# A change to a kernel

A Trainium2 kernel in raw Bass. Each change is traced through the code before it is run; then its result is given, and at the end why.

## The inputs

The reference program's inputs, by name, type and shape:

~~~text
x: float32 [4, 512, 512]
ctx_2048: float32 [4, 512, 512]
mask_Bx1xS2_ff0: float32 [4, 1, 512]
L0_attn_W_in: float32 [512, 1536]
L0_attn_b_in: float32 [1536]
L0_attn_W_out: float32 [512, 512]
L0_attn_b_out: float32 [512]
L0_attn_gamma: float32 [512]
L0_attn_beta: float32 [512]
L0_ffn_W_q: float32 [512, 128]
L0_ffn_keys: float32 [2, 64, 64]
L0_ffn_down_embed: float32 [1024, 512]
L0_ffn_up_embed: float32 [1024, 512]
L0_ffn_gate_w: float32 [512, 2048]
L0_ffn_up_w: float32 [512, 2048]
L0_ffn_down_w: float32 [2048, 512]
~~~

## The kernel

This version passes the check below. Parts that the changes do not touch are left out, as marked.

~~~python
from contextlib import ExitStack
import numpy as np
import concourse.bass as bass
from concourse import mybir
F32 = mybir.dt.float32
F32R = mybir.dt.float32r
BF16 = mybir.dt.bfloat16
I32 = mybir.dt.int32
U32 = mybir.dt.uint32
ALU = mybir.AluOpType
ACT = mybir.ActivationFunctionType
AX = mybir.AxisListType
P = 128
B, S, D = 4, 512, 512
KC = D // P
NT = B * S // P
TB = S // P
ROT = D // 2
F = 2048
GF = 256
GC = GF // P
NG = F // GF
NE, NK, TOPK, DQ = 1024, 64, 8, 64
LN_EPS = 1e-5
FP8_MAX, AMAX_EPS = 448.0, 1e-12
FP8_MIN_NORMAL = 2.0 ** -6
ROUND_TO_4_BITS = 1.5 * 2.0 ** 20
# ... lines 28 to 33 stand in the diff
    c = np.zeros((P, C_ALL), np.float32)
    c[:, C_ID:C_ID + P] = np.eye(P)
# ... lines 36 to 44 left out
    for t in range(TB):
        pos = (256 * (t // 2) + 2 * np.arange(P) + t % 2).astype(np.float32)
# ... lines 47 to 50 left out
class Steps:
    def __init__(self, eng, sem):
        self.eng, self.sem, self.base, self.n = eng, sem, 0, 0
    def did(self, instruction):
        instruction.then_inc(self.sem, 1)
        self.n += 1
        return self.n
    def wait(self, n=None):
        self.eng.wait_ge(self.sem, self.base + (self.n if n is None else n))
def decoder_layer(nc, x, ctx, mask, w_in, b_in, w_out, b_out, gamma, beta, w_q, keys, down_embed, up_embed,
                  gate_w, up_w, down_w, consts, out):
    x2_dram = nc.dram_tensor("x2_dram", (P, NT * D), F32, kind="Internal").ap()
    table_dram = nc.dram_tensor("table_dram", (NE, 2 * D), F32, kind="Internal").ap()
# ... lines 64 to 69 left out
    gate_v = gate_w.rearrange("(c p) f -> p c f", p=P)
    up_v = up_w.rearrange("(c p) f -> p c f", p=P)
    down_v = down_w.rearrange("(g c p) n -> p g c n", c=GC, p=P)
    with ExitStack() as whole:
        def sem(name):
            return whole.enter_context(nc.semaphore(name))
        def keep(name, shape, dt):
            return whole.enter_context(nc.sbuf_tensor(name, shape, dt))
        gu = [whole.enter_context(nc.psum_tensor(f"gu{i}", [P, 512], F32)) for i in range(4)]
        ob = [whole.enter_context(nc.psum_tensor(f"ob{i}", [P, 512], F32)) for i in range(4)]
# ... lines 80 to 83 left out
        neg_half = keep("neg_half", [P, 8], F32)
        ones_row = keep("ones_row", [1, P], F32)
        stat6 = keep("stat6", [P, TB, 6], F32)
# ... lines 87 to 90 left out
        var2 = keep("var2", [P, TB], F32)
        rstd2 = keep("rstd2", [P, TB], F32)
# ... lines 93 to 99 left out
        s_const, ident_in = sem("s_const"), sem("ident_in")
        s_pool_const = sem("s_pool_const")
        s_steps = sem("s_steps")
        s_psteps = sem("s_psteps")
        table_in = sem("table_in")
        x1t_mm = sem("x1t_mm")
        first_steps = []
        with ExitStack() as first:
            def sb(name, shape, dt):
                return first.enter_context(nc.sbuf_tensor(name, shape, dt))
# ... lines 110 to 137 left out
            carrier = sb("carrier", [1, 1], F32)
            amul = sb("amul", [P, KC], F32)
            x_in = [sem(f"x_in{b}") for b in range(B)]
            w_raw = [sem(f"w_raw{c}") for c in range(KC)]
            wo_raw = sem("wo_raw")
            vec_in = sem("vec_in")
            c_in = sem("c_in")
            w_hi_done, w_lo_done, wo_hi_done, wo_lo_done = (sem(n) for n in ("w_hi_done", "w_lo_done", "wo_hi_done", "wo_lo_done"))
            half_done, bet_ready, bias_mm, bias_done = sem("half_done"), sem("bet_ready"), sem("bias_mm"), sem("bias_done")
# ... lines 147 to 157 left out
            def tile(j):
                return xall[:, bass.ds(j * D, D)]
            @block.sync
            def _(sp):
# ... lines 162 to 203 left out
            def _(pool):
# ... lines 205 to 255 left out
            def _(act):
                def high_w(c):
                    act.wait_ge(w_raw[c], 16)
                    nc.scalar.activation(w_hi[:, c, :], stage[c % 2][:, 0:3 * D], ACT.Copy, scale=gam[:, c:c + 1]).then_inc(w_hi_done, 1)
# ... lines 260 to 320 left out
            def _(dve):
# ... lines 322 to 386 left out
                def normalise(b, i, later):
                    j = TB * b + i
                    if later or i >= 2:
                        dve.wait_ge(xt_mm, j - 1)
                    nc.vector.tensor_scalar(xhat[:, i % 2], tile(j), mv[:, bass.ds(j, 1), 0], rstd[:, bass.ds(j, 1)], ALU.subtract, ALU.mult).then_inc(xhat_done, 1)
# ... lines 392 to 507 left out
            def _(pe):
                def three(dst, lhs_hi, lhs_lo, rhs_hi, rhs_lo, start, stop):
                    nc.tensor.matmul(dst, lhs_hi, rhs_hi, start=start, stop=False)
                    nc.tensor.matmul(dst, lhs_hi, rhs_lo, start=False, stop=False)
                    return nc.tensor.matmul(dst, lhs_lo, rhs_hi, start=False, stop=stop)
# ... lines 513 to 618 left out
        with ExitStack() as second:
            def sb(name, shape, dt):
                return second.enter_context(nc.sbuf_tensor(name, shape, dt))
            x2_hi = sb("x2_hi", [P, KC, NT * P], F32R)
            x2_lo = sb("x2_lo", [P, KC, NT * P], F32R)
            gate_s = [[sb(f"gate_{h}{s}", [P, KC, GF], F32R) for h in ("hi", "lo")] for s in range(2)]
            up_s = [[sb(f"up_{h}{s}", [P, KC, GF], F32R) for h in ("hi", "lo")] for s in range(2)]
            down_s = [[sb(f"down_{h}{s}", [P, GC, D], F32R) for h in ("hi", "lo")] for s in range(2)]
            wq_s = [down_s[1][h][:, 0, :].rearrange("p (c n) -> p c n", c=KC) for h in range(2)]
            w_stage = [sb(f"w_stage{i}", [P, KC * GF], F32) for i in range(2)]
            mid = [sb(f"mid{c}", [P, 512], F32) for c in range(GC)]
            h_hi = sb("h_hi", [P, GC, 512], F32R)
            h_lo = sb("h_lo", [P, GC, 512], F32R)
# ... lines 632 to 638 stand in the diff
            route_i = sb("route_i", [P, TB, 2, TOPK], U32)
            best = sb("best", [P, NT, TOPK], F32)
            pick = sb("pick", [P, NT, TOPK], F32)
            prob = sb("prob", [P, NT, TOPK + 1], F32)
            pick_i = sb("pick_i", [P, NT, TOPK], I32)
            row_i = [sb(f"row_i{i}", [P, TOPK], I32) for i in range(2)]
            denom = sb("denom", [P, NT], F32)
# ... lines 646 to 651 stand in the diff
            mask_row = scratch[:, 6 * D:7 * D]
            ctx_f32 = ctx_q[:].bitcast(F32)
            qT = ctx_f32[:, 0:NT * P]
            routing = ctx_f32[:, NT * P:2 * NT * P].rearrange("p (b k s h n) -> p b k s h n", b=B, k=2, s=2, h=2)
            pairs = scratch[:, 0:TB * NK].rearrange("p (t a b) -> p t a b", t=TB, a=TOPK)
            chosen = scratch[:, TB * NK:2 * TB * NK].rearrange("p (t a b) -> p t a b", t=TB, a=TOPK)
            at_u = scratch[:, 2 * TB * NK:2 * TB * NK + 3 * TB * TOPK].bitcast(U32).rearrange("p (w t a) -> p w t a", w=3, t=TB)
# ... lines 659 to 664 stand in the diff
            whi_done, wlo_done = sem("whi_done"), sem("wlo_done")
            gate_mm, up_mm, silu_done, mid_done, hhi_done, hlo_done, down_mm, acc_done = (
# ... lines 667 to 701 stand in the diff
                    sp.dma_start(mask_row, mask[b, 0].partition_broadcast(P)).then_inc(mask_in, 16)
# ... lines 703 to 712 stand in the diff
                sp.wait_ge(key_zero, 1)
                for half in range(2):
                    for s in range(2):
                        sp.dma_start(key_sb[half * DQ:(half + 1) * DQ, s, half], keys[s]).then_inc(key_in, 16)
                sp.wait_ge(table_in, 32)
                sp.dma_start(last_row[:], table_dram[NE - 1].partition_broadcast(P)).then_inc(row_in, 16)
# ... lines 719 to 725 left out
                load(5, 1, 1)
                load_mask(3)
                store_x2(2)
                load(6, 1, 2)
# ... lines 730 to 754 stand in the diff
                        j = TB * b + 2 * k
                        sp.dma_start(out_tiles[b, k], xall[:, j * D:(j + 2) * D]).then_inc(stored, 16)
                sp.wait_ge(stored, 16 * 2 * B)
            def parts(g_set, r):
                return (gate_s[g_set], up_s[g_set], down_s[g_set], wq_s)[r]
            def flat(ap, r):
# ... lines 761 to 768 stand in the diff
                own.base, own.n = 0, (TB + 1) * (B - 1) + TB
                def low_w(m, g_set, r, slot):
                    pool.wait_ge(whi_done, m + 1)
                    hi, lo = parts(g_set, r)
# ... lines 773 to 779 stand in the diff
                        pool.wait_ge(x1t_mm, TB * b + i + 1)
                        nc.gpsimd.tensor_tensor(tile(TB * b + i), tile(TB * b + i), mask_row, ALU.add).then_inc(xm_done, 1)
                def power(b):
                    pool.wait_ge(v3_ready, b + 1)
# ... lines 784 to 801 stand in the diff
                low_w(1, 0, 1, 1)
                power(0)
                low_w(2, 0, 2, 0)
                low_w(3, 0, 3, 1)
# ... lines 806 to 815 left out
                for n in range(TB, BODY):
                    low_h(n, 0)
                    low_h(n, 1)
                    if n > TB:
                        r = n - TB - 1
                        low_w(load_index(2, r), 0, r, load_index(2, r) % 2)
# ... lines 822 to 859 stand in the diff
                        act.wait_ge(down_mm, TB * TB * (g - 1))
                    else:
# ... lines 862 to 869 stand in the diff
                        act.wait_ge(x1t_mm, j + 1)
                        if j >= TB:
                            act.wait_ge(q_done, j - TB + 1)
                        nc.scalar.activation(y_q[i], gu[i][:], ACT.Copy, scale=scale_x[:, 0:1]).then_inc(y_done, 1)
                def high_x2(b):
                    for i in range(TB):
# ... lines 876 to 896 stand in the diff
                high_w(2, 0, 0, 2, 0)
                high_w(3, 0, 0, 3, 1)
# ... lines 899 to 906 stand in the diff
                high_x2(3)
                for b in range(B):
                    act.wait_ge(query_mm, b + 1)
                    nc.scalar.activation(qT[:, b * S:(b + 1) * S].rearrange("p (k m o) -> p k o m", k=2, o=2), gu[b][:].rearrange("p (k o m) -> p k o m", k=2, o=2),
                                         ACT.Copy).then_inc(query_out, 1)
                high_w(6, 1, 1, 2, 0)
                unit(3, 0)
                unit(3, 1)
                for b in range(B):
                    act.wait_ge(route_mm, b + 1)
                    nc.scalar.activation(routing[:, b].rearrange("p k s h n -> p (k s h n)"), gu[b][:], ACT.Copy).then_inc(route_out, 1)
# ... lines 918 to 925 stand in the diff
                        high_w(load_index(2, r), 2, 0, r, load_index(2, r) % 2)
                act.wait_ge(soft_in, 1)
# ... lines 928 to 946 stand in the diff
                own.base, own.n = 0, first_steps[0]
                def quantise(b, tiles):
                    for i in tiles:
# ... lines 950 to 957 left out
                        own.wait()
                        own.did(nc.vector.tensor_scalar(m, m, FP8_MIN_NORMAL, ROUND_TO_4_BITS, ALU.max, ALU.mult))
                        own.wait()
                        own.did(nc.vector.tensor_tensor(y, y, m, ALU.add))
                        own.wait()
                        nc.vector.tensor_tensor(x_q[:, i].rearrange("p c n -> p (c n)"), y, m, ALU.subtract).then_inc(q_done, 1)
                def residual(b, tiles):
                    for i in tiles:
# ... lines 966 to 968 left out
                        nc.vector.scalar_tensor_tensor(tile(j), ob[i][:], unscale[:], tile(j), ALU.mult, ALU.add).then_inc(z2_done, 1)
                        dve.wait_ge(z2_done, j + 1)
                        own.did(nc.vector.bn_stats(stat6[:, i], tile(j)))
                def variance(ready):
                    own.wait()
                    for i in range(TB):
                        own.did(nc.vector.bn_aggr(mv2[:, i], stat6[:, i]))
                    own.wait()
                    nc.vector.tensor_scalar(var2[:], mv2[:, :, 1], LN_EPS, None, ALU.add).then_inc(ready, 1)
                def norm_stats(src, ready):
                    for i in range(TB):
                        own.did(nc.vector.bn_stats(stat6[:, i], src(i)))
                    variance(ready)
                def normalise(b, have, done):
                    dve.wait_ge(have, b + 1)
                    for i in range(TB):
                        nc.vector.tensor_scalar(tile(TB * b + i), tile(TB * b + i), mv2[:, i, 0:1], rstd2[:, i:i + 1], ALU.subtract, ALU.mult).then_inc(done, 1)
                def low_x2(b):
                    for i in range(TB):
                        j = TB * b + i
                        dve.wait_ge(h2_done, j + 1)
                        nc.vector.tensor_tensor(x2_lo[:, :, j * P:(j + 1) * P], gu[i][:].rearrange("p (c t) -> p c t", c=KC), x2_hi[:, :, j * P:(j + 1) * P].bitcast(F32), ALU.subtract).then_inc(l2_done, 1)
                def middle(n, c):
                    dve.wait_ge(silu_done, GC * n + c + 1)
                    dve.wait_ge(up_mm, GC * n + c + 1)
                    nc.vector.tensor_tensor(mid[c][:], gu[2 * c + 1][:], mid[c][:], ALU.mult).then_inc(mid_done, 1)
                def accumulate(n, tb, first=False):
                    if first:
                        dve.wait_ge(x2_out[tb], 16)
                    else:
                        own.wait()
                    for i in range(TB):
                        dve.wait_ge(down_mm, TB * n + i + 1)
                        nc.vector.tensor_tensor(tile(TB * tb + i), ob[i][:], tile(TB * tb + i), ALU.add).then_inc(acc_done, 1)
                def route(g):
                    ts = slice(TB * g, TB * g + TB)
# ... lines 1005 to 1008 left out
                    own.wait()
# ... lines 1010 to 1014 left out
                    own.wait()
                    for t in range(TB):
                        own.did(nc.vector.max(best[:, TB * g + t], pairs[:, t].rearrange("p a b -> p (a b)")))
                    own.wait()
                    for t in range(TB):
                        own.did(nc.vector.max_index(at_u[:, 0, t], best[:, TB * g + t], pairs[:, t].rearrange("p a b -> p (a b)")))
                    own.wait()
                    own.did(nc.vector.tensor_scalar(at_u[:, 1], at_u[:, 0], 3, None, ALU.logical_shift_right))
                    own.did(nc.vector.tensor_scalar(at_u[:, 2], at_u[:, 0], TOPK - 1, None, ALU.bitwise_and))
                    own.wait()
# ... lines 1025 to 1028 left out
                    own.wait()
                    wide = [P, TB, TOPK, TOPK]
                    for s in range(2):
                        own.did(nc.vector.tensor_tensor(chosen, at_f[:, s].unsqueeze(3).broadcast_to(wide), iota8[:].unsqueeze(1).unsqueeze(1).broadcast_to(wide), ALU.is_equal))
                        own.wait()
                        own.did(nc.vector.tensor_tensor(chosen, chosen, sel_f[:, s].unsqueeze(2).broadcast_to(wide), ALU.mult))
                        own.wait()
                        own.did(nc.vector.tensor_reduce(sel_f[:, 2 + s], chosen, AX.X, ALU.add))
                        own.wait()
                    own.did(nc.vector.scalar_tensor_tensor(pick[:, ts], sel_f[:, 2], float(NK), sel_f[:, 3], ALU.mult, ALU.add))
# ... lines 1039 to 1046 stand in the diff
                    dve.wait_ge(exp_done, 1)
                    own.did(nc.vector.tensor_reduce(denom[:], prob[:, :, 0:TOPK], AX.X, ALU.add))
                    own.wait()
                    own.did(nc.vector.reciprocal(denom[:], denom[:]))
                    own.did(nc.vector.tensor_scalar(pick[:], pick[:], float(NE), None, ALU.is_lt))
                    own.wait()
                    own.did(nc.vector.tensor_tensor(prob[:, :, 0:TOPK], prob[:, :, 0:TOPK], denom[:].unsqueeze(2).broadcast_to([P, NT, TOPK]), ALU.mult))
                    own.wait()
                    own.did(nc.vector.tensor_tensor(best[:], prob[:, :, 0:TOPK], pick[:], ALU.mult))
                    own.wait()
                    own.did(nc.vector.tensor_tensor(prob[:, :, 0:TOPK], prob[:, :, 0:TOPK], best[:], ALU.subtract))
                    own.wait()
# ... lines 1059 to 1093 stand in the diff
                    if i + 2 < TB:
                        quantise(0, (i + 2,))
                variance(v3_ready)
# ... lines 1097 to 1105 left out
                for n in range(1, TB - 1):
# ... lines 1107 to 1114 left out
                    normalise(n + 1, r3_ready, x2_done)
                low_x2(3)
                accumulate(2, 2, True)
                middle(3, 0)
# ... lines 1119 to 1166 stand in the diff
                    nc.tensor.matmul(dst, lhs[0], rhs[0], start=start, stop=False)
                    nc.tensor.matmul(dst, lhs[0], rhs[1], start=False, stop=False)
                    return nc.tensor.matmul(dst, lhs[1], rhs[0], start=False, stop=stop)
# ... lines 1170 to 1185 left out
                def gate_up(n, g_set, tb, c, w_loads):
                    cols = slice(tb * S, (tb + 1) * S)
                    fs = slice(c * P, (c + 1) * P)
                    if w_loads is not None:
                        pe.wait_ge(wlo_done, w_loads - 1)
                    for k in range(KC):
                        last = three(gu[2 * c][:], [w[:, k, fs] for w in gate_s[g_set]], (x2_hi[:, k, cols], x2_lo[:, k, cols]), k == 0, k == KC - 1)
                    last.then_inc(gate_mm, 1)
                    if w_loads is not None:
                        pe.wait_ge(wlo_done, w_loads)
                    for k in range(KC):
                        last = three(gu[2 * c + 1][:], [w[:, k, fs] for w in up_s[g_set]], (x2_hi[:, k, cols], x2_lo[:, k, cols]), k == 0, k == KC - 1)
                    last.then_inc(up_mm, 1)
                def down(n, g_set, w_loads, free):
                    pe.wait_ge(hlo_done, GC * n + GC)
                    if w_loads is not None:
                        pe.wait_ge(wlo_done, w_loads)
                    for i in range(TB):
# ... lines 1204 to 1210 stand in the diff
                def freed_pair(count, base):
                    return lambda i: pe.wait_ge(count, base + i // 2 + 1)
# ... lines 1213 to 1241 left out
                for b in range(B):
                    pe.wait_ge(mid_done, 3 * GC + b // 2 + 1)
                    for k in range(2):
                        for s in range(2):
                            at = s * (NT * P // 2) + (2 * b + k) * P
# ... lines 1247 to 1284 stand in the diff
    import numpy as _np
# ... lines 1286 to 1300 left out
~~~

## The check

Each version is built for the chip and then run in the instruction-level simulator with its race detector on. The run must end, and the outputs must be finite and agree with the reference within bounds. A version can fail by a data race, a semaphore race, a deadlock, NaN or inf, wrong values, a read of memory that it has not written, or a refusal by the build. The simulator fills memory that was never written with NaN and refuses most reads of bytes that still belong to an earlier tile.

## Change 1, to the kernel above

~~~diff
--- before.py
+++ after.py
@@ -28,6 +28,8 @@
 EXPONENT_BITS = 0x7F800000
 RING = 8
 BODY = 8
+UNITS = NG * TB
+EXPERT_UNITS = (BODY, UNITS - 2)
 C_ID, C_MIX, C_IOTA, C_TRIG = 0, P, 4 * P, 4 * P + TOPK
 C_ALL = C_TRIG + TB * 2 * P
 def shape_constants():
@@ -632,7 +634,6 @@
             scratch = sb("scratch", [P, 4 * 2 * D], F32)
             x2_tok = [sb(f"x2_tok{i}", [P, D], F32) for i in range(2)]
             last_row = sb("last_row", [P, 2 * D], F32)
-            carrier = sb("carrier2", [1, TOPK], F32)
             junk2 = sb("junk2", [P, D], BF16)
             key_sb = sb("key_sb", [P, 2, 2, NK], F32)
             route8 = sb("route8", [P, TB, 2, TOPK], F32)
@@ -646,6 +647,10 @@
             dots = sb("dots", [P, 2, TOPK + 1], F32)
             gates = sb("gates", [P, 2, TOPK + 1], F32)
             coef = sb("coef", [P, 2, TOPK + 1], F32)
+            stat6b = sb("stat6b", [P, 2, TB, 6], F32)
+            mv3 = sb("mv3", [P, 2, TB, 2], F32)
+            var3 = sb("var3", [P, 2, TB], F32)
+            rstd3 = sb("rstd3", [P, 2, TB], F32)
             y_q = [scratch[:, i * D:(i + 1) * D] for i in range(TB)]
             m_q = scratch[:, 7 * D:8 * D]
             x_q = scratch[:, 4 * D:6 * D].bitcast(BF16).rearrange("p (t c n) -> p t c n", t=TB, c=KC)
@@ -659,6 +664,9 @@
             at_f = scratch[:, 3 * TB * NK:3 * TB * NK + 2 * TB * TOPK].rearrange("p (w t a) -> p w t a", w=2, t=TB)
             sel_f = scratch[:, 4 * TB * NK:4 * TB * NK + 4 * TB * TOPK].rearrange("p (w t a) -> p w t a", w=4, t=TB)
             rows = [ctx_f32[:, k * 2 * D:(k + 1) * 2 * D] for k in range(4)] + [scratch[:, k * 2 * D:(k + 1) * 2 * D] for k in range(4)]
+            h_end = [part[:].rearrange("p c n -> p (c n)").rearrange("p (c n) -> p c n", c=GC) for part in gate_s[NG % 2]]
+            def h_of(n):
+                return h_end if n == UNITS - 1 else (h_hi, h_lo)
             mask_in, w_in_s, key_in, x2_out, row_in, x2_in = sem("mask_in"), [sem("w_in0"), sem("w_in1")], sem("key_in"), [sem(f"x2_out{b}") for b in range(B)], sem("row_in"), [sem("x2_in0"), sem("x2_in1")]
             y_done, q_done, xm_done, cross_mm, z2_done, v3_ready, r3_ready, x2_done, x2t_mm, h2_done, l2_done = (
                 sem(n) for n in ("y_done", "q_done", "xm_done", "cross_mm", "z2_done", "v3_ready", "r3_ready", "x2_done", "x2t_mm", "h2_done", "l2_done"))
@@ -667,35 +675,37 @@
                 sem(n) for n in ("gate_mm", "up_mm", "silu_done", "mid_done", "hhi_done", "hlo_done", "down_mm", "acc_done"))
             query_mm, query_out, route_mm, route_out, soft_in, exp_done = (sem(n) for n in ("query_mm", "query_out", "route_mm", "route_out", "soft_in", "exp_done"))
             idx_ready, row_got, dot_done, gate_done, coef_done, pick_done = sem("idx_ready"), [sem(f"row_got{k}") for k in range(TOPK)], sem("dot_done"), sem("gate_done"), sem("coef_done"), sem("pick_done")
-            key_zero, rows_clear, carried = sem("key_zero"), sem("rows_clear"), sem("carried")
+            key_zero, rows_clear = sem("key_zero"), sem("rows_clear")
             var_out, rstd_out, y_out, stored = sem("var_out"), sem("rstd_out"), sem("y_out"), sem("stored")
             block = second.enter_context(nc.Block())
             def tile(j):
                 return xall[:, bass.ds(j * D, D)]
             def load_index(g, r):
-                return 3 * g + r + 1 if not isinstance(g, int) or g else r
-            LOOP_TILES, LAST_TILES, LAST_UNITS = 6, NT - 2 * 6, 6
-            def slots(tiles, n):
-                order = [(t, k) for t in range(tiles) for k in range(TOPK + 1)]
-                return [order[len(order) * s // n:len(order) * (s + 1) // n] for s in range(n)]
-            LOOP_SLOTS = slots(LOOP_TILES, GC * BODY)
-            LAST_SLOTS = slots(LAST_TILES, GC * LAST_UNITS) + [[]] * (GC * (BODY - LAST_UNITS))
+                return 3 * g + r + 1 if g else r
+            PICKS = [(t, k) for t in range(NT) for k in range(TOPK + 1)]
+            N_SLOTS = 3 * (EXPERT_UNITS[1] - EXPERT_UNITS[0])
+            def dots_before(n, s):
+                slot = 3 * (n - EXPERT_UNITS[0]) + s
+                return len(PICKS) * min(max(slot, 0), N_SLOTS) // N_SLOTS
+            def sums_before(n, s):
+                done = dots_before(n, s)
+                return done if done == len(PICKS) else max(done - 1, 0)
+            def next_slot(n, s):
+                return (n, s + 1) if s < 2 else (n + 1, 0)
             ROWS_EARLY, ROWS_LATE = (0, 1, 6, 7), (2, 3, 4, 5)
             @block.sync
             def _(sp):
-                loads = [0]
                 def load(m, g, r):
-                    if not isinstance(m, int) or m >= 2:
+                    if m >= 2:
                         sp.wait_ge(whi_done, m - 1)
                         sp.wait_ge(wlo_done, m - 1)
-                    half, done = w_stage[loads[0] % 2], w_in_s[loads[0] % 2]
-                    loads[0] += 1
+                    half, done = w_stage[m % 2], w_in_s[m % 2]
                     if r == 3:
                         sp.dma_start(half[:, 0:KC * P].rearrange("p (c n) -> p c n", c=KC), w_q_v).then_inc(done, 16)
                     elif r == 2:
-                        sp.dma_start(half[:].rearrange("p (c n) -> p c n", c=GC), down_v[:, bass.ds(g, 1)].squeeze(1)).then_inc(done, 16)
+                        sp.dma_start(half[:].rearrange("p (c n) -> p c n", c=GC), down_v[:, g]).then_inc(done, 16)
                     else:
-                        sp.dma_start(half[:].rearrange("p (c n) -> p c n", c=KC), (gate_v, up_v)[r][:, :, bass.ds(g * GF, GF)]).then_inc(done, 16)
+                        sp.dma_start(half[:].rearrange("p (c n) -> p c n", c=KC), (gate_v, up_v)[r][:, :, g * GF:(g + 1) * GF]).then_inc(done, 16)
                 def load_mask(b):
                     if b:
                         sp.wait_ge(xm_done, TB * b)
@@ -703,10 +713,10 @@
                 def store_x2(b):
                     sp.wait_ge(x2_done, TB * (b + 1))
                     sp.dma_start(x2_dram[:, b * TB * D:(b + 1) * TB * D], xall[:, b * TB * D:(b + 1) * TB * D]).then_inc(x2_out[b], 16)
-                def load_x2(t, par):
-                    if not isinstance(t, int) or t >= 2:
+                def load_x2(t):
+                    if t >= 2:
                         sp.wait_ge(dot_done, (TOPK + 1) * (t - 1))
-                    sp.dma_start(x2_tok[par][:], x2_dram[:, bass.ds(t * D, D)]).then_inc(x2_in[par], 16)
+                    sp.dma_start(x2_tok[t % 2][:], x2_dram[:, t * D:(t + 1) * D]).then_inc(x2_in[t % 2], 16)
                 load_mask(0)
                 load(0, 0, 0)
                 load(1, 0, 1)
@@ -730,25 +740,19 @@
                 store_x2(3)
                 for b in range(B):
                     sp.wait_ge(x2_out[b], 16)
-                load_x2(0, 0)
-                load_x2(1, 1)
+                load_x2(0)
+                load_x2(1)
                 for r in range(3):
                     load(load_index(2, r), 2, r)
-                def body(gg, tiles, t0, last):
-                    queue = [("w", g, r) for g in range(1 if last else 2) for r in range(3)]
-                    more = [t for t in range(tiles) if not last or t + 2 < tiles]
-                    while queue or more:
-                        if queue:
-                            _, g, r = queue.pop(0)
-                            load(load_index(2 * gg + 1 + g, r), 2 * gg + 1 + g, r)
-                        if more:
-                            t = more.pop(0)
-                            load_x2(t0 + t + 2, t % 2)
-                start = loads[0]
-                with sp.Fori(1, 3) as gg:
-                    body(gg, LOOP_TILES, (gg - 1) * LOOP_TILES, False)
-                assert (loads[0] - start) % 2 == 0
-                body(3, LAST_TILES, 2 * LOOP_TILES, True)
+                def unit_of_dot(i):
+                    return min(n for n in range(*EXPERT_UNITS) if dots_before(n + 1, 0) > i)
+                waiting = [(TB * (g - 2) + (2, 3, TB + 1)[r], 0, g, r) for g in range(3, NG) for r in range(3)]
+                waiting += [(unit_of_dot((TOPK + 1) * (t - 1) - 1), 1, t, 0) for t in range(2, NT)]
+                for _, tokens, a, r in sorted(waiting):
+                    if tokens:
+                        load_x2(a)
+                    else:
+                        load(load_index(a, r), a, r)
                 for b in range(B):
                     for k in range(2):
                         sp.wait_ge(y_out, TB * b + 2 * k + 2)
@@ -761,8 +765,6 @@
                 return ap.rearrange("p c n -> p (c n)") if r == 3 else ap[:].rearrange("p c n -> p (c n)")
             def stage_of(r, slot):
                 return w_stage[slot][:, 0:KC * P] if r == 3 else w_stage[slot][:]
-            def slot_parity(ahead, r):
-                return (3 * (1 + ahead) + r + 1) % 2
             @block.gpsimd
             def _(pool):
                 own = Steps(pool, s_psteps)
@@ -773,7 +775,8 @@
                     nc.gpsimd.tensor_tensor(flat(lo, r), stage_of(r, slot), flat(hi, r).bitcast(F32), ALU.subtract).then_inc(wlo_done, 1)
                 def low_h(n, c):
                     pool.wait_ge(hhi_done, GC * n + c + 1)
-                    nc.gpsimd.tensor_tensor(h_lo[:, c], mid[c][:], h_hi[:, c].bitcast(F32), ALU.subtract).then_inc(hlo_done, 1)
+                    hi, lo = h_of(n)
+                    nc.gpsimd.tensor_tensor(lo[:, c], mid[c][:], hi[:, c].bitcast(F32), ALU.subtract).then_inc(hlo_done, 1)
                 def add_mask(b):
                     pool.wait_ge(mask_in, 16 * (b + 1))
                     for i in range(TB):
@@ -784,18 +787,16 @@
                     if b:
                         pool.wait_ge(x2_done, TB * b)
                     nc.gpsimd.tensor_tensor(rstd2[:], var2[:], neg_half[:, 0:TB], ALU.pow).then_inc(r3_ready, 1)
-                def gather(t, k, par):
+                def gather(t, k):
                     if k == 0:
                         pool.wait_ge(idx_ready, t + 1)
-                    if not isinstance(t, int) or t >= 1:
+                    if t:
                         pool.wait_ge(pick_done, (TOPK + 1) * (t - 1) + k + 1)
-                        pool.wait_ge(carried, TOPK * t + k)
-                    nc.gpsimd.tensor_tensor(carrier[0:1, k:k + 1], neg_half[0:1, 0:1], neg_half[0:1, 0:1], ALU.mult).then_inc(carried, 1)
-                    nc.gpsimd.indirect_dma_start(rows[k], None, table_dram[:, :], bass.IndirectOffsetOnAxis(ap=row_i[par][:, k:k + 1], axis=0),
+                    nc.gpsimd.indirect_dma_start(rows[k], None, table_dram[:, :], bass.IndirectOffsetOnAxis(ap=row_i[t % 2][:, k:k + 1], axis=0),
                                                  bounds_check=NE - 1, oob_is_err=False).then_inc(row_got[k], 16)
                 def gather_first(i):
                     pool.wait_ge(rows_clear, i + 1)
-                    gather(0, (ROWS_EARLY + ROWS_LATE)[i], 0)
+                    gather(0, (ROWS_EARLY + ROWS_LATE)[i])
                 nc.gpsimd.memset(key_sb[:], 0.0).then_inc(key_zero, 1)
                 add_mask(0)
                 low_w(0, 0, 0, 0)
@@ -822,38 +823,30 @@
                         gather_first(r)
                 for i in range(BODY - TB - 1, TOPK):
                     gather_first(i)
-                def body(gg, plan, t0, last):
-                    for n in range(BODY):
-                        for c in range(GC):
-                            low_h(BODY * gg + n, c)
-                            s = GC * n + c
-                            if last and n > TB and c == 0:
-                                final_power(n - TB - 1)
-                            if c == 1 and n % TB and not (last and n > TB):
-                                r, ahead = n % TB - 1, n // TB
-                                m = load_index(2 * gg + 1 + ahead, r)
-                                low_w(m, (1 + ahead) % 2, r, slot_parity(ahead, r))
-                            if s:
-                                follow(plan[s - 1], t0, last)
-                    follow(plan[GC * BODY - 1], t0, last)
                 def final_power(b):
                     pool.wait_ge(var_out, b + 1)
-                    if b:
-                        pool.wait_ge(y_out, TB * b)
-                    nc.gpsimd.tensor_tensor(rstd2[:], var2[:], neg_half[:, 0:TB], ALU.pow).then_inc(rstd_out, 1)
-                def follow(picks, t0, last):
-                    for t, k in picks:
-                        if k < TOPK and not (last and t == LAST_TILES - 1):
-                            gather(t0 + t + 1, k, (t + 1) % 2)
-                with pool.Fori(1, 3) as gg:
-                    body(gg, LOOP_SLOTS, (gg - 1) * LOOP_TILES, False)
-                body(3, LAST_SLOTS, 2 * LOOP_TILES, True)
+                    nc.gpsimd.tensor_tensor(rstd3[:, b % 2], var3[:, b % 2], neg_half[:, 0:TB], ALU.pow).then_inc(rstd_out, 1)
+                def follow(n, s):
+                    for t, k in PICKS[sums_before(n, s):sums_before(*next_slot(n, s))]:
+                        if k < TOPK and t + 1 < NT:
+                            gather(t + 1, k)
+                for n in range(BODY, UNITS):
+                    follow(n, 0)
+                    follow(n, 1)
+                    low_h(n, 0)
+                    low_h(n, 1)
+                    if n % TB and n // TB + 1 < NG:
+                        m = load_index(n // TB + 1, n % TB - 1)
+                        low_w(m, (n // TB + 1) % 2, n % TB - 1, m % 2)
+                    if n > UNITS - TB:
+                        final_power(n - (UNITS - TB) - 1)
+                    follow(n, 2)
                 final_power(B - 1)
             @block.scalar
             def _(act):
                 def high_w(m, g, g_set, r, slot):
-                    act.wait_ge(w_in_s[slot], 16 * ((m - slot) // 2 + 1) if isinstance(m, int) else w_count(m, slot))
-                    if r == 3 or (isinstance(g, int) and g < 2):
+                    act.wait_ge(w_in_s[slot], 16 * ((m - slot) // 2 + 1))
+                    if r == 3 or g < 2:
                         if r == 2 and g == 1:
                             act.wait_ge(query_mm, B)
                     elif r == 2:
@@ -862,8 +855,6 @@
                         act.wait_ge(up_mm, GC * TB * (g - 1))
                     hi = parts(g_set, r)[0]
                     nc.scalar.activation(flat(hi, r), stage_of(r, slot), ACT.Copy).then_inc(whi_done, 1)
-                def w_count(m, slot):
-                    return 8 * (m - slot) + 16
                 def scaled(b):
                     for i in range(TB):
                         j = TB * b + i
@@ -876,21 +867,26 @@
                         j = TB * b + i
                         act.wait_ge(x2t_mm, j + 1)
                         nc.scalar.activation(x2_hi[:, :, j * P:(j + 1) * P], gu[i][:].rearrange("p (c t) -> p c t", c=KC), ACT.Copy).then_inc(h2_done, 1)
-                def unit(n, c, first=False):
+                def silu(n, c):
                     act.wait_ge(gate_mm, GC * n + c + 1)
-                    if not first:
+                    if n:
                         act.wait_ge(hlo_done, GC * (n - 1) + c + 1)
                     nc.scalar.activation(mid[c][:], gu[2 * c][:], ACT.Silu).then_inc(silu_done, 1)
+                def high_h(n, c):
                     act.wait_ge(mid_done, GC * n + c + 1)
-                    if not first:
+                    if n and n < UNITS - 1:
                         act.wait_ge(down_mm, TB * n)
-                    nc.scalar.activation(h_hi[:, c], mid[c][:], ACT.Copy).then_inc(hhi_done, 1)
-                def expert(t, t_par, k):
-                    pos = (TOPK + 1) * t + k
-                    act.wait_ge(dot_done, pos + 1)
-                    nc.scalar.activation(gates[:, t_par, k:k + 1], dots[:, t_par, k:k + 1], ACT.Silu).then_inc(gate_done, 1)
-                    act.wait_ge(gate_done, pos + 1)
-                    nc.scalar.activation(coef[:, t_par, k:k + 1], gates[:, t_par, k:k + 1], ACT.Copy, scale=prob[:, bass.ds(t, 1), k]).then_inc(coef_done, 1)
+                    nc.scalar.activation(h_of(n)[0][:, c], mid[c][:], ACT.Copy).then_inc(hhi_done, 1)
+                def unit(n, c):
+                    silu(n, c)
+                    high_h(n, c)
+                def experts(n, s):
+                    for pos in range(dots_before(n, s), dots_before(*next_slot(n, s))):
+                        t, k = PICKS[pos]
+                        act.wait_ge(dot_done, pos + 1)
+                        nc.scalar.activation(gates[:, t % 2, k:k + 1], dots[:, t % 2, k:k + 1], ACT.Silu).then_inc(gate_done, 1)
+                        act.wait_ge(gate_done, pos + 1)
+                        nc.scalar.activation(coef[:, t % 2, k:k + 1], gates[:, t % 2, k:k + 1], ACT.Copy, scale=prob[:, t, k:k + 1]).then_inc(coef_done, 1)
                 scaled(0)
                 high_w(0, 0, 0, 0, 0)
                 high_w(1, 0, 0, 1, 1)
@@ -899,8 +895,8 @@
                 scaled(1)
                 for n in range(TB - 1):
                     high_x2(n)
-                    unit(n, 0, n == 0)
-                    unit(n, 1, n == 0)
+                    unit(n, 0)
+                    unit(n, 1)
                     if n + 2 < TB:
                         scaled(n + 2)
                         high_w(load_index(1, n), 1, 1, n, load_index(1, n) % 2)
@@ -918,8 +914,10 @@
                 def clear_row(k):
                     nc.scalar.activation(rows[k], neg_half[:, 0:1].broadcast_to([P, 2 * D]), ACT.Copy, scale=0.0).then_inc(rows_clear, 1)
                 for n in range(TB, BODY):
-                    unit(n, 0)
-                    unit(n, 1)
+                    silu(n, 0)
+                    silu(n, 1)
+                    high_h(n, 0)
+                    high_h(n, 1)
                     clear_row(ROWS_EARLY[n - TB])
                     if n > TB:
                         r = n - TB - 1
@@ -928,19 +926,18 @@
                 nc.scalar.activation(prob[:, :, 0:TOPK], prob[:, :, 0:TOPK], ACT.Exp).then_inc(exp_done, 1)
                 for k in ROWS_LATE:
                     clear_row(k)
-                def body(gg, plan, t0, last):
-                    for n in range(BODY):
-                        for c in range(GC):
-                            unit(BODY * gg + n, c)
-                            if c == 1 and n % TB and not (last and n > TB):
-                                r, ahead = n % TB - 1, n // TB
-                                g = 2 * gg + 1 + ahead
-                                high_w(load_index(g, r), g, (1 + ahead) % 2, r, slot_parity(ahead, r))
-                            for t, k in plan[GC * n + c]:
-                                expert(t0 + t, t % 2, k)
-                with act.Fori(1, 3) as gg:
-                    body(gg, LOOP_SLOTS, (gg - 1) * LOOP_TILES, False)
-                body(3, LAST_SLOTS, 2 * LOOP_TILES, True)
+                for n in range(BODY, UNITS):
+                    silu(n, 0)
+                    experts(n, 0)
+                    silu(n, 1)
+                    experts(n, 1)
+                    high_h(n, 0)
+                    high_h(n, 1)
+                    if n % TB and n // TB + 1 < NG:
+                        g, r = n // TB + 1, n % TB - 1
+                        m = load_index(g, r)
+                        high_w(m, g, g % 2, r, m % 2)
+                    experts(n, 2)
             @block.vector
             def _(dve):
                 own = Steps(dve, s_steps)
@@ -1039,8 +1036,8 @@
                     own.did(nc.vector.tensor_tensor(prob[:, ts, 0:TOPK], best[:, ts], best[:, ts, 0:1].broadcast_to([P, TB, TOPK]), ALU.subtract))
                     own.wait()
                     own.did(nc.vector.tensor_copy(pick_i[:, ts], pick[:, ts]))
-                def copy_rows(t, par):
-                    nc.vector.tensor_copy(row_i[par][:], pick_i[:, bass.ds(t, 1)].squeeze(1)).then_inc(idx_ready, 1)
+                def copy_rows(t):
+                    nc.vector.tensor_copy(row_i[t % 2][:], pick_i[:, t]).then_inc(idx_ready, 1)
                 def probabilities():
                     own.wait()
                     nc.vector.tensor_copy(denom[:], best[:, :, 0]).then_inc(soft_in, 1)
@@ -1059,35 +1056,35 @@
                     own.did(nc.vector.tensor_reduce(prob[:, :, TOPK], prob[:, :, 0:TOPK], AX.X, ALU.add))
                     own.wait()
                     own.did(nc.vector.tensor_copy(prob[:, :, 0:TOPK], best[:]))
-                def dot(t, body_t, k, last):
-                    par = body_t % 2
+                def dot(pos):
+                    t, k = PICKS[pos]
+                    par = t % 2
                     if k == 0:
-                        dve.wait_ge(x2_in[par], x2_count(t, par))
-                        if not (last and body_t == LAST_TILES - 1):
-                            copy_rows(t + 1, (body_t + 1) % 2)
+                        dve.wait_ge(x2_in[par], 16 * (t // 2 + 1))
+                        if t + 1 < NT:
+                            copy_rows(t + 1)
                     if k < TOPK:
                         dve.wait_ge(row_got[k], 16 * (t + 1))
                     row = rows[k] if k < TOPK else last_row[:]
-                    if not isinstance(t, int) or t or k:
-                        dve.wait_ge(dot_done, (TOPK + 1) * t + k)
+                    if pos:
+                        dve.wait_ge(dot_done, pos)
                     nc.vector.tensor_tensor_reduce(out=junk2[:], in0=x2_tok[par][:], in1=row[:, 0:D], scale=1.0, scalar=0.0, op0=ALU.mult, op1=ALU.add,
                                                    accum_out=dots[:, par, k:k + 1]).then_inc(dot_done, 1)
-                def x2_count(t, par):
-                    return 8 * (t - par) + 16
-                def add_expert(t, body_t, k):
-                    pos = (TOPK + 1) * t + k
+                def add_expert(pos):
+                    t, k = PICKS[pos]
                     dve.wait_ge(coef_done, pos + 1)
                     row = rows[k] if k < TOPK else last_row[:]
-                    if not isinstance(t, int) or t or k:
+                    if pos:
                         dve.wait_ge(pick_done, pos)
-                    nc.vector.scalar_tensor_tensor(tile(t), row[:, D:2 * D], coef[:, body_t % 2, k:k + 1], tile(t), ALU.mult, ALU.add).then_inc(pick_done, 1)
-                def experts(picks, t0, last):
-                    for a, (t, k) in enumerate(picks):
-                        dot(t0 + t, t, k, last)
-                        if a:
-                            add_expert(t0 + picks[a - 1][0], *picks[a - 1])
-                    if picks:
-                        add_expert(t0 + picks[-1][0], *picks[-1])
+                    nc.vector.scalar_tensor_tensor(tile(t), row[:, D:2 * D], coef[:, t % 2, k:k + 1], tile(t), ALU.mult, ALU.add).then_inc(pick_done, 1)
+                def experts(n, s):
+                    first, end = dots_before(n, s), dots_before(*next_slot(n, s))
+                    for pos in range(first, end):
+                        dot(pos)
+                        if pos:
+                            add_expert(pos - 1)
+                    if first < end == len(PICKS):
+                        add_expert(end - 1)
                 quantise(0, (0, 1))
                 for i in range(TB):
                     residual(0, (i,))
@@ -1119,48 +1116,60 @@
                 middle(3, 1)
                 for n in range(TB, BODY):
                     middle(n, 0)
-                    accumulate(n - 1, (n - 1) % TB, n == TB)
-                    middle(n, 1)
                     route(n - TB)
                     if n == TB:
                         own.wait()
-                        copy_rows(0, 0)
+                        copy_rows(0)
+                    middle(n, 1)
+                    accumulate(n - 1, (n - 1) % TB, n == TB)
                 probabilities()
                 own.wait()
                 dve.wait_ge(row_in, 16)
-                def body(gg, plan, t0, last):
-                    for n in range(BODY):
-                        unit = BODY * gg + n
-                        middle(unit, 0)
-                        experts(plan[GC * n], t0, last)
-                        dve.wait_ge(acc_done, TB * (unit - 1))
-                        dve.wait_ge(pick_done, picks_before(plan, t0, GC * n + 1))
-                        tb = (n - 1) % TB
-                        for i in range(TB):
-                            dve.wait_ge(down_mm, TB * (unit - 1) + i + 1)
-                            nc.vector.tensor_tensor(tile(TB * tb + i), ob[i][:], tile(TB * tb + i), ALU.add).then_inc(acc_done, 1)
-                        if last and n > TB:
-                            dve.wait_ge(acc_done, TB * unit)
-                            norm_stats(lambda i: tile(TB * tb + i), var_out)
-                        middle(unit, 1)
-                        if last and n > TB:
-                            normalise(tb, rstd_out, y_out)
-                        dve.wait_ge(acc_done, TB * unit)
-                        experts(plan[GC * n + 1], t0, last)
-                def picks_before(plan, t0, s):
-                    return (TOPK + 1) * t0 + sum(len(p) for p in plan[:s])
-                with dve.Fori(1, 3) as gg:
-                    body(gg, LOOP_SLOTS, (gg - 1) * LOOP_TILES, False)
-                last_unit = 4 * BODY - 1
-                body(3, LAST_SLOTS, 2 * LOOP_TILES, True)
-                dve.wait_ge(acc_done, TB * last_unit)
-                for i in range(TB):
-                    dve.wait_ge(down_mm, TB * last_unit + i + 1)
-                    nc.vector.tensor_tensor(tile(TB * (B - 1) + i), ob[i][:], tile(TB * (B - 1) + i), ALU.add).then_inc(acc_done, 1)
-                    dve.wait_ge(acc_done, TB * last_unit + i + 1)
-                    own.did(nc.vector.bn_stats(stat6[:, i], tile(TB * (B - 1) + i)))
-                variance(var_out)
-                normalise(B - 1, rstd_out, y_out)
+                def add_down(unit, i):
+                    dve.wait_ge(down_mm, TB * unit + i + 1)
+                    j = TB * (unit % TB) + i
+                    nc.vector.tensor_tensor(tile(j), ob[i][:], tile(j), ALU.add).then_inc(acc_done, 1)
+                def final_stats(b, i):
+                    dve.wait_ge(acc_done, TB * (UNITS - TB + b) + i + 1)
+                    own.did(nc.vector.bn_stats(stat6b[:, b % 2, i], tile(TB * b + i)))
+                def final_variance(b):
+                    own.wait()
+                    for i in range(TB):
+                        own.did(nc.vector.bn_aggr(mv3[:, b % 2, i], stat6b[:, b % 2, i]))
+                    own.wait()
+                    if b >= 2:
+                        dve.wait_ge(rstd_out, b - 1)
+                    nc.vector.tensor_scalar(var3[:, b % 2], mv3[:, b % 2, :, 1], LN_EPS, None, ALU.add).then_inc(var_out, 1)
+                def final_normalise(b):
+                    dve.wait_ge(rstd_out, b + 1)
+                    for i in range(TB):
+                        nc.vector.tensor_scalar(tile(TB * b + i), tile(TB * b + i), mv3[:, b % 2, i, 0:1], rstd3[:, b % 2, i:i + 1], ALU.subtract, ALU.mult).then_inc(y_out, 1)
+                for n in range(BODY, UNITS):
+                    middle(n, 0)
+                    experts(n, 0)
+                    if n > UNITS - TB + 1:
+                        final_normalise(n - (UNITS - TB) - 2)
+                    middle(n, 1)
+                    experts(n, 1)
+                    dve.wait_ge(acc_done, TB * (n - 1))
+                    if sums_before(n, 2):
+                        dve.wait_ge(pick_done, sums_before(n, 2))
+                    for i in range(TB):
+                        add_down(n - 1, i)
+                        if n > UNITS - TB:
+                            final_stats(n - (UNITS - TB) - 1, i)
+                    if n > UNITS - TB:
+                        final_variance(n - (UNITS - TB) - 1)
+                    dve.wait_ge(acc_done, TB * n)
+                    experts(n, 2)
+                add_down(UNITS - 1, 0)
+                final_stats(B - 1, 0)
+                final_normalise(B - 2)
+                for i in range(1, TB):
+                    add_down(UNITS - 1, i)
+                    final_stats(B - 1, i)
+                final_variance(B - 1)
+                final_normalise(B - 1)
             @block.tensor
             def _(pe):
                 def three(dst, lhs, rhs, start, stop):
@@ -1204,7 +1213,7 @@
                         free(i)
                         ts = slice(i * P, (i + 1) * P)
                         for c in range(GC):
-                            last = three(ob[i][:], (h_hi[:, c, ts], h_lo[:, c, ts]), [w[:, c] for w in down_s[g_set]], c == 0, c == GC - 1)
+                            last = three(ob[i][:], [h[:, c, ts] for h in h_of(n)], [w[:, c] for w in down_s[g_set]], c == 0, c == GC - 1)
                         last.then_inc(down_mm, 1)
                 def freed(count, base):
                     return lambda i: pe.wait_ge(count, base + i + 1)
@@ -1247,38 +1256,17 @@
                             last = nc.tensor.matmul(gu[b][:, (2 * k + s) * P:(2 * k + s + 1) * P], qT[:, at:at + P], key_sb[:, s].rearrange("p h n -> p (h n)"),
                                                     start=True, stop=True, skip_group_check=True)
                     last.then_inc(route_mm, 1)
-                for n in range(TB, BODY):
-                    tb = n % TB
+                for n in range(TB, UNITS):
+                    g, tb = n // TB, n % TB
                     for c in range(GC):
                         if n == TB:
                             pe.wait_ge(route_out, 2 * c + 2)
                         else:
                             pe.wait_ge(mid_done, GC * (n - 1) + c + 1)
-                        gate_up(n, 1, tb, c, 6 if n == TB and c == 0 else None)
-                        if c == 0:
-                            down(n - 1, 0 if n == TB else 1, 7 if n == TB + 1 else None, freed(acc_done, TB * (n - 2)))
-                def body(gg):
-                    for n in range(BODY):
-                        unit, g_set, tb = BODY * gg + n, n // TB, n % TB
-                        g = 2 * gg + n // TB
-                        for c in range(GC):
-                            pe.wait_ge(mid_done, GC * (unit - 1) + c + 1)
-                            gate_up(unit, g_set, tb, c, load_index(g, 1) + 1 if tb == 0 and c == 0 else None)
-                            if c == 0:
-                                prev = (n - 1) // TB % 2
-                                down(unit - 1, prev, load_index(g, 2) + 1 if tb == 1 else None, freed(acc_done, TB * (unit - 2)))
-                with pe.Fori(1, 3) as gg:
-                    body(gg)
-                body(3)
-                for c in range(GC):
-                    pe.wait_ge(hlo_done, GC * (4 * BODY - 1) + c + 1)
-                    for i in range(TB):
-                        if c == 0:
-                            pe.wait_ge(acc_done, TB * (4 * BODY - 2) + i + 1)
-                        ts = slice(i * P, (i + 1) * P)
-                        last = three(ob[i][:], (h_hi[:, c, ts], h_lo[:, c, ts]), [w[:, c] for w in down_s[1]], c == 0, c == GC - 1)
-                        if c == GC - 1:
-                            last.then_inc(down_mm, 1)
+                        gate_up(n, g % 2, tb, c, load_index(g, 1) + 1 if tb == 0 and c == 0 else None)
+                    g_done = (n - 1) // TB
+                    down(n - 1, g_done % 2, load_index(g_done, 2) + 1 if g_done and tb == 1 else None, freed(acc_done, TB * (n - 2)))
+                down(UNITS - 1, (NG - 1) % 2, None, freed(acc_done, TB * (UNITS - 2)))
 _INS = ["x", "ctx_2048", "mask_Bx1xS2_ff0", "L0_attn_W_in", "L0_attn_b_in", "L0_attn_W_out", "L0_attn_b_out", "L0_attn_gamma",
         "L0_attn_beta", "L0_ffn_W_q", "L0_ffn_keys", "L0_ffn_down_embed", "L0_ffn_up_embed", "L0_ffn_gate_w", "L0_ffn_up_w", "L0_ffn_down_w"]
 def kernel(**inputs):
~~~

### Trace

1. The diff, hunk by hunk.
 - Constants: UNITS = 32, EXPERT_UNITS = (8, 30).
 - SBUF: `carrier2` goes; `stat6b`, `mv3`, `var3`, `rstd3` come, doubled by batch parity.
 - `h_end` views `gate_s[0]` and serves unit 31. Semaphore `carried` goes.
 - Slot plan: 144 picks over 66 slots, three per unit.
 - SP: a sorted list replaces the loops; `w_stage` and `x2_tok` are indexed by m % 2 and t % 2.
 - Pool: `gather` loses the carrier multiply; `follow`, `low_h`, `low_w`, `final_power` are reordered.
 - ACT: `unit` splits into `silu` and `high_h`.
 - DVE: sums trail dots by one; `accumulate` follows `route` and `middle(n, 1)`; the final norm is split by tile.
 - PE: `down(n - 1)` follows both `gate_up` calls; the loops are unrolled.

2. Space. Additions are 192 + 64 + 32 + 32 = 320 bytes, less the small carrier. The large printed tensors (xall, ctx, x2, weights, scratch and the rest) come to about 206 KiB and the printed small ones add about 3 KiB, which is already above the roughly 208 KiB that the Trainium skill's SBUF page calls usable. The base builds, so its real limit is higher; the keeps of lines 80 to 99 are left out, so no total can be formed. Growth is small.

3. `h_end`. `gate_s[0]` is [P, 4, 256], 1024 F32R elements, and the view is [P, 2, 512]: equal size. Could group 6's gate weights still be read? They are last read in `gate_up(27)`. `high_h(31, c)` waits `mid_done` 63 or 64, and `middle(31, c)` waited `up_mm` of unit 31, later on PE; the PE page says matmuls complete in order. No group 8 load exists (`n // TB + 1 < NG`). The lo half is written after `hhi_done`. `down(31)` waits `hlo_done` 64 and reads `h_of(31)` with `down_s[1]`. Closed. Skipping the `down_mm` wait is right for n = 31, since `h_hi` is not touched.

4. PE order against ACT. At n = 4, `gate_up(4, 0)` waits `route_out` 2 and `gate_up(4, 1)` waits 4, then comes `down(3)`. Would ACT block before `silu(4, 1)`? It issues `silu(n, 0)`, `silu(n, 1)`, then `high_h`, whose wait is `down_mm` 16. `down(3)` needs `hlo_done` 8 and `acc_done` 9 to 12, given by `accumulate(2, 2, True)`. At n = 20: `gate_up` needs `mid_done` 39, 40; `down(19)` needs `hlo_done` 40 and `acc_done` 73 to 76, which DVE gives in iteration 19. At n = 31, `down(30)` needs `acc_done` 117 to 120, from iteration 30. No cycle. Each gu pair is reused after `mid_done`, each ob bank after `acc_done`, so the banks are kept apart.

5. Weight counts. g = 1: `load_index(1, 1) + 1` = 6 and, in down, 7, as the removed lines had. g = 7: 24 and 25, the last load being m = 24. `high_w` for m = 10, slot 0, waits 16·6 = 96: even m from 0 to 10 are six loads. Overwriting group g−2 waits `up_mm` 8(g−1) or `down_mm` 16(g−1), met in iteration 4(g−1).

6. SP list. Weight keys run 6, 7, 9, 10, 11, 13 and onward, so m rises. m = 12 waits for m = 10, converted at unit 9, which is its key. x2 for t = 2 needs dot 8; `dots_before(9,0)` = 6, `dots_before(10,0)` = 13, so its key is 9. It is needed by dot 18, in slot 8, unit 10. Can x2 hold back a weight for ever? A weight of key u stands behind x2 loads of key at most u−1, and its conversion comes at least two units later. The last, t = 15, needs dot 125, inside the expert units. Each x2_in semaphore has one load in flight: `load_x2(t)` waits until t−2's dots are done.

7. Experts. Slot (8,0): `dots_before` 0 to 2, DVE runs dot 0, dot 1, sum 0, and `sums_before(8,1)` = 1. A middle slot starts with its first dot and then adds the sum left over, whose coefficient ACT made in the slot before. The last slot (29,2) runs from 141 to 144 and adds sum 143 at its end. `gather(t + 1, k)` waits `pick_done` 9t + k + 1, the exact last reader of `rows[k]`. The dot that needs it comes nine picks later, at least three slots after the freeing sum, so Pool has reached it. Pool runs follow(n,0), follow(n,1) before `low_h(n, 0)`; those sums need `silu(n, 1)`, which needs only `hlo_done` of unit n−1. No cycle.

8. Indices. `copy_rows(t + 1)` overwrites `row_i` last read by the gathers of t−1; DVE has waited all eight `row_got` at 16t. Gather t+1 at k = 0 waits `idx_ready` t + 2. Does losing the carrier drop an order? Its product was never used, and the `pick_done` wait stands directly before the DMA on the same queue. The remaining waits cover the row buffer and the index; the `carried` wait goes with its increments.

9. Tile updates. Before `add_down(n - 1, i)` DVE waits `acc_done` 4(n−1) and `pick_done` for every issued sum: 3 at n = 8, 144 at n = 30. Afterwards it waits `acc_done` 4n before further sums. At n = 8, sum 0 touches tile 0, last accumulated for unit 4; `middle(8, 0)` follows an `up_mm` that PE gave after `down(6)` had waited `acc_done` 24. Covered. In n = 4 to 7 the moved `accumulate` keeps its x2_out or own wait, and each `down_mm` carries the earlier `acc_done`.

10. Final norm. n = 29, 30, 31 give b = 0, 1, 2, with `acc_done` thresholds starting 4·28 + 1. `final_normalise(0)` at n = 30 waits `rstd_out` 1, from Pool n = 29; b = 1 at n = 31 waits for Pool n = 30, which does not need unit 31. Tail: `final_normalise(2)` needs Pool n = 31, reached once `high_h(31)` runs on `mid_done` 64. b = 3 finishes after the loop. No cycle.

11. Reuse with parity. `var3[0]` at b = 2 waits `rstd_out` 1, b = 3 waits 2. `rstd3[0]` is rewritten by Pool at b = 2 with the old `y_out` wait gone. Is `final_normalise(0)` past its reads? Pool waits `var_out` 3, signalled in DVE iteration 31, after `final_normalise(0)` in iteration 30; the Vector queue is strict FIFO and the Vector page has a next op start only once the pipe empties. DVE also waited for later own steps before that signal. Closed by `pool.wait_ge(var_out, b + 1)`, though it rests on engine order and not on a direct wait. `mv3` reuse stays on DVE, with own waits between. Tiles 0 to 3 have all their sums before n = 29.

12. Operands. `prob[:, t, k:k + 1]` is [P, 1]; `down_v[:, g]` is three-dimensional as its target; `rstd3[:, b % 2]` and `var3[:, b % 2]` are [P, 4] against `neg_half` of 4, all SBUF, legal for Pool. bn_aggr writes `mv3` before any read.

13. Weighing. No fault is found. The riskiest new access is Pool's rewrite of `rstd3`, closed by the `var_out` wait through DVE order; next is the bare gather, closed by `pick_done`. The forecast is that the version passes, with some doubt left by the hidden lines and the space total.

Verdict before the run: it passes the check (chance of passing: 79 in 100).

### Result

The version passed the check. It also gave the right result on a Trainium2 chip.

## Why change 1 passed

A near version deadlocked:

~~~text
DeadlockException: Deadlock detected!
simulate(): machine quiescent with 11 timeline(s) still parked — deadlock:
  Core 0: ACT waits for DVE, DVE waits for SP, SP waits for ACT.
  The program has branches, so an instruction said to be still to come may never run.
  Core 0: ACT is stuck at I-3501 (Activation, kernel.py:887): dot_done (Sem206) is 36 and must be >= 37. DVE I-9193 (ISA, kernel.py:1071) would add 1, but comes 3 instructions after I-5151, where DVE is stuck; 107 more instructions would add to it.
[cut]
~~~

From that version to this one:

~~~diff
--- before.py
+++ after.py
@@ -747,5 +747,5 @@
                 def unit_of_dot(i):
                     return min(n for n in range(*EXPERT_UNITS) if dots_before(n + 1, 0) > i)
-                waiting = [(TB * (g - 2) + 1 + r if r else TB * (g - 2) + 3, 0, g, r) for g in range(3, NG) for r in range(3)]
+                waiting = [(TB * (g - 2) + (2, 3, TB + 1)[r], 0, g, r) for g in range(3, NG) for r in range(3)]
                 waiting += [(unit_of_dot((TOPK + 1) * (t - 1) - 1), 1, t, 0) for t in range(2, NT)]
                 for _, tokens, a, r in sorted(waiting):
~~~

The place most likely to break is SP's single in-order list of loads. A weight load that must wait for a conversion can hold back the `load_x2` that the earlier dots need.

`load(m, g, r)` waits for `whi_done` m − 1. Down weight (4, 2) is m = 15, so it needs m = 13 converted. ACT does that in unit 13, after `experts(13, 1)`, which covers dots 34 to 36. Dot 36 is t = 4, k = 0, and needs `load_x2(4)`, keyed 12.

The near version keyed m = 15 at 4·2 + 1 + 2 = 11, ahead of it. Hence the message: ACT needs `dot_done` 37 with 36 there, DVE waits for SP, SP waits for ACT. The message does not name SP's load; the counts make m = 15 likely.

Here `(2, 3, TB + 1)[r]` gives key 13, so `load_x2(4)` goes first. In general (g, 2) is keyed 4g − 3, the unit that converts (g, 0). An x2 load of the same key stands behind it, but its first dot is ten dots after the one that frees its buffer, in a later unit; ACT has passed that `high_w` by then. The rule comes from the code's waits, and the message confirms the cycle.

The trace in hindsight. Step 6 came nearest: it has the keys 6, 7, 9, 10, 11, 13 and the fact that m = 12 waits for a conversion in its own key's unit. It asked only whether x2 loads can hold back a weight. The near version failed the other way, a weight holding back an x2 load, so the real risk was closed only in part.
Step 5: "met in iteration 4(g−1)" is false for `up_mm`, which reaches 8(g−1) in iteration 4(g−1) − 1.
Step 7: "needs only `hlo_done` of unit n−1": `silu` also waits for `gate_mm`.
Step 11: "a next op start only once the pipe empties": the Vector page adds that a next op that is not held starts earlier.
Step 2 left the space total open; the build settles it.

To carry over. When one in-order queue issues loads from a sorted list, compare each entry's wait with every load placed behind it: the consumer of a later load must not stand before the instruction that frees the earlier one.
